# A change to a kernel

A Trainium2 kernel in raw Bass. Each change is traced through the code before it is run; then its result is given, and at the end why.

## The inputs

From the reference program:

~~~python
kernel_name = 'mk_macaron_d1_jaxref_r8_cac156'
_drawn_inputs = setup_inputs
def setup_inputs(seed: int=0):
    np.random.seed(seed)
    _w = jnp.asarray
    def _L0_attn_setup():
        import jax, jax.numpy as jnp
        import numpy as np
        B, M, D, H, K, V = (4, 256, 128, 16, 64, 64)
        key = jax.random.key(seed)
        ks = jax.random.split(key, 5)
        return {'x': jax.random.normal(ks[0], (B, M, D), dtype=jnp.float32), 'P_q': jax.random.normal(ks[1], (H, D, K), dtype=jnp.float32) * 0.02, 'P_k': jax.random.normal(ks[2], (H, D, K), dtype=jnp.float32) * 0.02, 'P_v': jax.random.normal(ks[3], (H, D, V), dtype=jnp.float32) * 0.02, 'P_o': jax.random.normal(ks[4], (H, D, V), dtype=jnp.float32) * 0.02}
    _L0_attn_in = _L0_attn_setup()
    def _L0_ffn_setup():
        import jax, jax.numpy as jnp
        import numpy as np
        B, S, H = (2, 256, 128)
        E, F, K = (64, 64, 8)
        G, TG = (8, 4)
        SCALE = 2.5
        F_SH = 64
        def _gate(x, gate_w, gate_bias):
            scores = jax.nn.sigmoid(x @ gate_w.T)
            sc = scores + gate_bias[None, :]
            T = x.shape[0]
            group_scores = jax.lax.top_k(sc.reshape(T, G, E // G), 2)[0].sum(-1)
            _, gidx = jax.lax.top_k(group_scores, TG)
            gmask = jnp.zeros((T, G), sc.dtype).at[jnp.arange(T)[:, None], gidx].set(1.0)
            smask = jnp.repeat(gmask, E // G, axis=1)
            masked = jnp.where(smask > 0, sc, -jnp.inf)
            _, tidx = jax.lax.top_k(masked, K)
            tw = jnp.take_along_axis(scores, tidx, axis=1)
            tw = tw / (tw.sum(-1, keepdims=True) + 1e-20)
            return (tidx, tw * SCALE)
        key = jax.random.key(seed)
        ks = jax.random.split(key, 9)
        def w(k, shape, fan_in):
            return jax.random.normal(k, shape, jnp.float32) / np.float32(np.sqrt(fan_in))
        return {'hidden_states': jax.random.normal(ks[0], (B, S, H), jnp.float32), 'gate_w': w(ks[1], (E, H), H), 'gate_bias': jax.random.normal(ks[2], (E,), jnp.float32) * 0.01, 'We_gate': w(ks[3], (E, H, F), H), 'We_up': w(ks[4], (E, H, F), H), 'We_down': w(ks[5], (E, F, H), F), 'Ws_gate': w(ks[6], (H, F_SH), H), 'Ws_up': w(ks[7], (H, F_SH), H), 'Ws_down': w(ks[8], (F_SH, H), F_SH)}
    _L0_ffn_in = _L0_ffn_setup()
    _d = {'L0_attn_x': _L0_attn_in['x'], 'L0_attn_P_q': _L0_attn_in['P_q'], 'L0_attn_P_k': _L0_attn_in['P_k'], 'L0_attn_P_v': _L0_attn_in['P_v'], 'L0_attn_P_o': _L0_attn_in['P_o'], 'L0_ffn_gate_w': _L0_ffn_in['gate_w'], 'L0_ffn_gate_bias': _L0_ffn_in['gate_bias'], 'L0_ffn_We_gate': _L0_ffn_in['We_gate'], 'L0_ffn_We_up': _L0_ffn_in['We_up'], 'L0_ffn_We_down': _L0_ffn_in['We_down'], 'L0_ffn_Ws_gate': _L0_ffn_in['Ws_gate'], 'L0_ffn_Ws_up': _L0_ffn_in['Ws_up'], 'L0_ffn_Ws_down': _L0_ffn_in['Ws_down']}
    _x0 = _d['L0_attn_x']
    _d['L0_attn_x'] = jax.random.normal(jax.random.fold_in(jax.random.key(seed), 1), (16, 256, 128), dtype=_x0.dtype)
    del _x0
    return _d
def setup_inputs(seed=0):
    import zlib
    import numpy as np
    out = dict(_drawn_inputs(seed))
    spreads = {}
    factors = {'L0_attn_P_q': 6.67, 'L0_attn_P_k': 8.0}
    for name, (base, spread) in spreads.items():
        noise = np.random.default_rng([zlib.crc32(name.encode()), seed]).standard_normal(out[name].shape)
        drawn = base * np.exp(spread * noise) if base else spread * noise
        out[name] = jnp.asarray(drawn.astype(out[name].dtype))
    for name, factor in factors.items():
        out[name] = (out[name] * factor).astype(out[name].dtype)
    return out
~~~

## The kernel

This version passes the check below. Parts that the changes do not touch are left out, as marked.

~~~python
from contextlib import ExitStack
from dataclasses import dataclass
import concourse.bass as bass
from concourse import mybir
F32 = mybir.dt.float32
F32R = mybir.dt.float32r
BF16 = mybir.dt.bfloat16
I32 = mybir.dt.int32
ALU = mybir.AluOpType
ACT = mybir.ActivationFunctionType
AX_X = mybir.AxisListType.X
PE_ONLY = [mybir.EngineType.PE]
POOL_ONLY = [mybir.EngineType.Pool]
P = 128
# ... lines 15 to 17 left out
NG = 8
# ... lines 19 to 22 left out
H = 16
HD = 64
SEQ = 256
# ... lines 26 to 31 left out
MASKED = -1.0e30
# ... lines 33 to 35 left out
HIDS = 4
GROUP = 16
LEAD_A = 3
SPARSE = 4
# ... lines 40 to 74 left out
def chunk_tiles(c):
    return slice(c * CT, (c + 1) * CT)
class Parts:
    pass
def persistent_buffers(ctx, nc):
    def sb(name, shape, dt=F32):
        return ctx.enter_context(nc.sbuf_tensor("r_" + name, shape, dt))
# ... lines 82 to 93 left out
    b.mask = sb("mask", [P, SPARSE, CT * E], BF16)
# ... lines 95 to 108 left out
def spacer(nc, b, spare_cleared):
    done = [0]
    def space(pool):
        if done[0] >= 1:
            pool.wait_ge(spare_cleared, done[0])
        nc.gpsimd.memset(b.spare[:, :], 0.0).then_inc(spare_cleared, 1)
        done[0] += 1
    return space
def router(ctx, nc, tag, order, w, x_all, b, x_rows, f):
    me = Parts()
    def sem(name):
        return ctx.enter_context(nc.semaphore(tag + name))
    ln_step, rstd_step, xn_turned, xT_done = sem("ln_step"), sem("rstd_step"), sem("xn_turned"), sem("xT_done")
    logits_done, score_done, route_step = sem("logits_done"), sem("score_done"), sem("route_step")
    mix_turned, mixT_done, mix_stored = sem("mix_turned"), sem("mixT_done"), sem("mix_stored")
    run_zero, count_done, count_read = sem("run_zero"), sem("count_done"), sem("count_read")
    plan_step = sem("plan_step")
    rank_done, rank_read, place_step = sem("rank_done"), sem("rank_read"), sem("place_step")
    weigh_step = sem("weigh_step")
    idx_done, scattered = sem("idx_done"), sem("scattered")
    def xn_of(r):
        return me.d.xn[:, :, :] if r.dense >= 0 else b.xk[:, r.sparse]
    def xT_of(r):
        return me.d.xT[:, r.dense % 2] if r.dense >= 0 else b.xT_s[:, :]
    def score_of(r):
        return me.d.score[:, :] if r.dense >= 0 else b.score_k[:, r.sparse, :]
    def by_tile(t, n):
        return t.rearrange("p (t n) -> p t n", n=n)
    def on_tensor(pe, misc, take_misc):
        def turn_xn(r):
            pe.wait_ge(ln_step, LN_STEPS * r.front + 3)
            take_misc(xT_done, r.front + 1)
            for j in range(CT):
                mm = nc.tensor.transpose(misc[:, j * P:(j + 1) * P], xn_of(r)[:, j, :], w["ident"][:, :])
            mm.then_inc(xn_turned, 1)
        def logits(r):
            take_misc(score_done, r.n + 1)
            for j in range(CT):
                mm = nc.tensor.matmul(misc[:, j * E:(j + 1) * E], xT_of(r)[:, j * P:(j + 1) * P], w["gw"][:, :],
                                      start=True, stop=True)
            mm.then_inc(logits_done, 1)
        def turn_mix(r):
            pe.wait_ge(route_step, steps_before(order, r.n + 1))
            take_misc(mixT_done, r.dense + 1)
            for j in range(CT // 2):
                mm = nc.tensor.transpose(misc[:, j * P:(j + 1) * P], me.d.mix[:, j * P:(j + 1) * P], w["ident"][:, :])
            mm.then_inc(mix_turned, 1)
# ... lines 156 to 162 stand in the diff
        def rank(k):
            take_misc(rank_read, k + 1)
            nc.tensor.matmul(misc[:, 0:CT * E], w["before"][:, :], b.mask[:, k, :], start=True, stop=False)
            nc.tensor.matmul(misc[:, 0:CT * E], w["ones"][:, :], b.run[:, k, :], start=False, stop=True)\
                .then_inc(rank_done, 1)
        return turn_xn, logits, turn_mix, count, rank
    def on_scalar(act, misc):
        def copy_xT(r, free=None):
            act.wait_ge(xn_turned, r.front + 1)
            if r.dense >= 2:
                act.wait_ge(*free)
            elif r.sparse >= 1:
                act.wait_ge(logits_done, r.front)
            nc.scalar.copy(xT_of(r), misc[:, :]).then_inc(xT_done, 1)
        def sigmoid(r):
            act.wait_ge(logits_done, r.front + 1)
            if r.dense >= 1:
                before = max(q.n for q in order[:r.n] if q.dense >= 0)
                act.wait_ge(route_step, steps_before(order, before + 1))
            nc.scalar.activation(score_of(r), misc[:, 0:CT * E], ACT.Sigmoid).then_inc(score_done, 1)
        def copy_mixT(r):
            act.wait_ge(mix_turned, r.dense + 1)
            if r.dense >= 1:
                act.wait_ge(mix_stored, 32 * r.dense)
            nc.scalar.copy(me.d.mixT[:, :], misc[:, 0:CHUNK // 2]).then_inc(mixT_done, 1)
        return copy_xT, sigmoid, copy_mixT
    def on_vector(dve, misc):
        tt, V = nc.vector.tensor_tensor, nc.vector
        stats, moments, rstd, hold = b.stats, b.moments, b.rstd, b.hold
        biased, kept, chosen, top8, total, inv = b.biased, b.kept, b.chosen, b.top8, b.total, b.inv
        h4, l4, h2, m2, l2, h1, m1, l1 = b.h4, b.l4, b.h2, b.m2, b.l2, b.h1, b.m1, b.l1
        gscore, rank, keep, drop = b.gscore, b.rank, b.keep, b.drop
        def v8(t):
            return t[:, :].rearrange("p (g e) -> p g e", e=E // NG)
        def by_group(t):
            return t[:, :].rearrange("p (g a) -> p g a", a=1).to_broadcast([P, CT * NG, E // NG])
# ... lines 199 to 221 left out
        def route(r, i):
            base = steps_before(order, r.n)
# ... lines 224 to 231 left out
            elif i < steps_of(r):
                dve.wait_ge(route_step, base + i)
# ... lines 234 to 285 left out
            elif r.sparse >= 0:
                k = r.sparse
                mask, run = by_tile(b.mask[:, k, :], E), by_tile(b.run[:, k, :], E)
                if i == 18:
                    ins = tt(b.mask[:, k, :], chosen[:, :], kept[:, :], ALU.not_equal)
                elif i < 22:
                    if i == 19 and k == 0:
                        dve.wait_ge(run_zero, 1)
                    ins = tt(run[:, i - 18, :], run[:, i - 19, :], mask[:, i - 19, :], ALU.add)
                elif i == 22:
                    ins = tt(b.run[:, k + 1, 0:E], run[:, 3, :], mask[:, 3, :], ALU.add)
                else:
                    return
            elif i == 18:
                ins = tt(chosen[:, :], chosen[:, :], kept[:, :], ALU.not_equal)
            elif i == 19:
                ins = tt(chosen[:, :], chosen[:, :], score, ALU.mult)
            elif i == 20:
                ins = V.tensor_reduce(total[:, :], ties, AX_X, ALU.add)
            elif i == 21:
                ins = V.tensor_scalar(total[:, :], total[:, :], 1e-20, None, ALU.add)
            elif i == 22:
                ins = V.reciprocal(inv[:, :], total[:, :])
            elif i == 23:
                ins = V.tensor_scalar(inv[:, :], inv[:, :], SCALE, None, ALU.mult)
            elif i == 24:
                ins = tt(by_tile(me.d.mix[:, :], E), ties,
                         inv[:, :].rearrange("p (t a) -> p t a", a=1).to_broadcast([P, CT, E]), ALU.mult)
            else:
                return
            ins.then_inc(route_step, 1)
        def plan(i):
            scan = b.scan
            if i > 1:
                dve.wait_ge(plan_step, i - 1)
            if i == 0:
                dve.wait_ge(count_done, 1)
                V.tensor_scalar(b.cnt_i[:, :], misc[:, 0:E], float(P - 1), None, ALU.add).then_inc(count_read, 1)
                return
            if i == 1:
                dve.wait_ge(count_read, 1)
# ... lines 327 to 333 stand in the diff
                src, dst = (i - 3) % 2, (i - 2) % 2
                ins = tt(scan[:, dst, PAD:], scan[:, src, PAD:], scan[:, src, PAD - k:PAD + E - k], ALU.add)
            elif i == 9:
                ins = tt(b.behind[:, :, :], scan[:, 0, PAD:].rearrange("p (a e) -> p a e", a=1).to_broadcast([P, CT, E]),
                         w["tile_no"][:, :].rearrange("p (t a) -> p t a", a=1).to_broadcast([P, CT, E]), ALU.is_le)
            elif i == 10:
                ins = V.tensor_reduce(b.owner[:, :], b.behind[:, :, :], AX_X, ALU.add)
            elif i == 11:
                ins = V.tensor_copy(b.ids[:, :], b.owner[:, :])
            elif i == 12:
                ins = V.tensor_scalar(b.wrap[:, :], b.owner[:, :], 0.0, float(E), ALU.is_equal, ALU.mult)
            else:
                ins = V.scalar_tensor_tensor(b.ids_high[:, :], b.owner[:, :], -1.0, b.wrap[:, :], ALU.add, ALU.add)
            ins.then_inc(plan_step, 1)
        def place(k, i):
            start = b.scan[:, 0, PAD - 1:PAD + E - 1].rearrange("p (a e) -> p a e", a=1).to_broadcast([P, CT, E])
            val, ptop = b.val[:, k, :], b.ptop[:, k]
            if i == 0:
                dve.wait_ge(rank_done, k + 1)
                dve.wait_ge(plan_step, 8)
                V.scalar_tensor_tensor(by_tile(val, E), by_tile(misc[:, 0:CT * E], E), 1.0, start, ALU.add, ALU.add)\
                    .then_inc(rank_read, 1)
            elif i == 1:
                dve.wait_ge(rank_read, k + 1)
                tt(val, val, b.mask[:, k, :], ALU.mult).then_inc(place_step, 1)
            elif i == 2:
                dve.wait_ge(place_step, 2 * k + 1)
                V.memset(b.hold[:, 3:4], 0.0)
                for t in range(CT):
                    ins = V.max(ptop[:, t, :], b.val[:, k, t * E:(t + 1) * E])
                ins.then_inc(place_step, 1)
            elif i == 3:
                dve.wait_ge(place_step, 2 * k + 2)
                V.tensor_scalar(b.idx[:, f, CT * k:CT * (k + 1), :], ptop, -1.0, None, ALU.add).then_inc(idx_done, 1)
        def weigh(k, i):
            w8, eqt = b.w8[:, f, CT * k:CT * (k + 1), :], b.eqt
# ... lines 370 to 373 left out
            if i < W_STEPS * CT:
                t, j = i // W_STEPS, i % W_STEPS
                cols = slice(t * E, (t + 1) * E)
# ... lines 377 to 463 left out
def quads(ctx, nc, tag, w, x_all, banks, b, q, x_rows, y_rows, r, chunk_of, before_banks=()):
    def sem(name):
        return ctx.enter_context(nc.semaphore(tag + name))
    A, B = (banks[0], banks[1]), (banks[2], banks[3])
    C = banks[4]
# ... lines 469 to 477 left out
    def on_tensor(pe):
        def turn(j):
# ... lines 480 to 487 left out
            for t in range(CT):
                src = b.xk[:, j, t, :] if j < SPARSE else q.xq[:, (j - SPARSE) % 3, t, :]
                mm = nc.tensor.transpose(A[j % 2][:, t * P:(t + 1) * P], src, w["ident"][:, :])
            mm.then_inc(turned, 1)
# ... lines 492 to 502 left out
        def gate_up(j):
# ... lines 504 to 508 left out
            for t in range(CT):
                wt = w["gu"][:, :, e[t], :] if j < SPARSE else \
                    w["gu"][:, :, bass.ds(e[t], 1), :].rearrange("p k a f -> p k (a f)")
                mm = nc.tensor.matmul(B[j % 2][:, t * P:(t + 1) * P], q.xqT[:, j % 2, t * P:(t + 1) * P], wt,
                                      start=True, stop=True)
            mm.then_inc(gu_done, 1)
        def turn_hid(j):
# ... lines 516 to 518 left out
            for u in range(2):
                mm = nc.tensor.transpose(C[:, u * P:(u + 1) * P], q.hid[:, j % 2, u * P:(u + 1) * P], w["ident"][:, :])
            mm.then_inc(hid_turned, 1)
        def down(j):
# ... lines 523 to 529 left out
            for t in range(CT):
                n, side = divmod(t, 2)
                rows = slice(side * F, (side + 1) * F)
                if i < 0:
                    wt = w["wd"][rows, E, :]
                elif side:
# ... lines 536 to 538 left out
                mm = nc.tensor.matmul(ends[:, side, n, :], q.hidT[rows, j % 2, n, :], wt,
                                      start=True, stop=True)
            mm.then_inc(y_done, 1)
# ... lines 542 to 577 left out
    def on_vector(dve):
# ... lines 579 to 585 left out
        def take_y(j):
            dve.wait_ge(y_done, j + 1)
            if j < SPARSE:
                x = x_all[:, chunk_tiles(chunk_of[j]), :].rearrange("p (n s) d -> p s n d", s=2)
                for side in range(2):
                    ins = nc.vector.scalar_tensor_tensor(x[:, side], ends[:, side], 0.5, x[:, side],
# ... lines 592 to 644 left out
def quad_buffers(ctx, nc, tag):
    def sb(name, shape, dt=F32):
        return ctx.enter_context(nc.sbuf_tensor(tag + name, shape, dt))
# ... lines 648 to 653 left out
def dense_buffers(ctx, nc, tag, b):
    def sb(name, shape, dt=F32):
        return ctx.enter_context(nc.sbuf_tensor(tag + name, shape, dt))
# ... lines 657 to 662 left out
def dense(ctx, nc, tag, w, x_all, gate_bank, up_bank, acc, misc, d, mix_rows, r, routes, ready=None, split=None, before_banks=()):
    def sem(name):
        return ctx.enter_context(nc.semaphore(tag + name))
# ... lines 666 to 677 left out
    def on_tensor(pe, take_misc):
        def up(g):
# ... lines 680 to 687 left out
            experts = slice(2 * p, 2 * p + rows // F)
# ... lines 689 to 698 left out
        def down(g):
# ... lines 700 to 707 left out
            mm = nc.tensor.matmul(acc[:, :], w["wd"][0:rows, 2 * p, :], d.hid[0:rows, g % HIDS, :],
                                  start=(p == 0), stop=(p == PAIRS))
            if p == PAIRS:
                mm.then_inc(chunk_done, 1)
        def turn_y(c):
            pe.wait_ge(yT_done, c + 1)
            take_misc(x_updated, c + 1)
            for j in range(CT):
                mm = nc.tensor.transpose(misc[:, j * P:(j + 1) * P], d.yT[:, j * P:(j + 1) * P], w["ident"][:, :])
            mm.then_inc(y_turned, 1)
# ... lines 718 to 800 left out
def row_norm(ctx, nc, w, x_all):
    TB = SEQ // P
    def sb(name, shape, dt=F32):
        return ctx.enter_context(nc.sbuf_tensor("n_" + name, shape, dt))
    def sem(name):
        return ctx.enter_context(nc.semaphore("n_" + name))
# ... lines 807 to 814 left out
    def row_tiles(b):
        return slice(b * TB, (b + 1) * TB) if isinstance(b, int) else bass.ds(b * TB, TB)
    def on_tensor(pe, bank):
        def turn_row():
            for j in range(TB):
                mm = nc.tensor.transpose(bank[:, j * P:(j + 1) * P], xn[:, j, :], w["ident"][:, :])
            mm.then_inc(xn_turned, 1)
        return turn_row
    def on_scalar(act, bank):
        def xT_high(n, side):
            act.wait_ge(xn_turned, n + 1)
            nc.scalar.copy(xT_hi[:, side, :], bank[:, 0:SEQ]).then_inc(xT_hi_done, 1)
        return xT_high
    def on_vector(dve, bank):
# ... lines 829 to 846 left out
        def xT_low(n, side):
            dve.wait_ge(xT_hi_done, n + 1)
            nc.vector.tensor_tensor(xT_lo[:, side, :], bank[:, 0:SEQ], xT_hi[:, side, :].bitcast(F32),
# ... lines 850 to 868 left out
def attention(nc, w, x_all, banks, psum, rows, b, mix_rows, y_rows, first, second, gathered, added):
    TB = SEQ // P
    NB = x_all.shape[1] // TB
    QUADS = H // 4
    STEPS = NB * QUADS
    PER_CHUNK = CHUNK // SEQ
# ... lines 875 to 878 left out
    scores = [[psum[2 * pair + h] for h in range(2)] for pair in range(2)]
# ... lines 880 to 883 left out
    with ExitStack() as ctx:
        def sb(name, shape, dt=F32):
            return ctx.enter_context(nc.sbuf_tensor("a_" + name, shape, dt))
        def sem(name):
            return ctx.enter_context(nc.semaphore("a_" + name))
        qT = sb("qT", [P, 2, 2, SEQ])
        kT = sb("kT", [P, 2, 2, SEQ])
        v = sb("v", [P, 2, TB, 4 * HD])
# ... lines 892 to 918 left out
        def front_score(b_):
            half = b_ * TB % CT
            scores = second.d.score[:, :] if b_ >= SPARSE * PER_CHUNK else b.score_k[:, b_ // PER_CHUNK, :]
            return scores[:, half * E:(half + TB) * E]
# ... lines 923 to 930 left out
        def row_tiles(b):
            return slice(b * TB, (b + 1) * TB) if isinstance(b, int) else bass.ds(b * TB, TB)
# ... lines 933 to 939 left out
        def _(pe):
# ... lines 941 to 944 left out
            def front_turn(b_):
                pe.wait_ge(c_ln, LN_STEPS * b_ + 3)
                take_k(c_xT, b_ + 1)
                for j in range(TB):
                    mm = nc.tensor.transpose(k_bank[:, j * P:(j + 1) * P],
                                             front_xn(b_, j), w["ident"][:, :])
                mm.then_inc(c_turned, 1)
            def front_logits(b_):
                pe.wait_ge(c_xT, b_ + 1)
                take_k(c_exp, b_ + 1)
                for j in range(TB):
                    mm = nc.tensor.matmul(k_bank[:, j * E:(j + 1) * E], front_xT_of(b_)[:, j * P:(j + 1) * P], w["gw"][:, :],
                                          start=True, stop=True)
                mm.then_inc(c_logits, 1)
# ... lines 959 to 980 left out
            def project_qk(c, k, a):
                s, b = at(c, k)
                side, quad = k // QUADS % 2, k % QUADS
                xh, xl = xT_hi[:, side, :], xT_lo[:, side, :]
# ... lines 985 to 991 left out
                kind = ("pq", "pk")[a]
                for pair in range(2):
                    cols = slice((2 * quad + pair) * P, (2 * quad + pair + 1) * P)
                    o = (q_bank, k_bank)[a][:, pair * SEQ:(pair + 1) * SEQ]
                    hi, lo = w[kind + "_hi"][:, cols], w[kind + "_lo"][:, cols]
                    nc.tensor.matmul(o, hi, xh, start=True, stop=False)
                    nc.tensor.matmul(o, lo, xh, start=False, stop=False)
                    mm = nc.tensor.matmul(o, hi, xl, start=False, stop=True)
                mm.then_inc(proj_done, 1)
            def project_v(c, k):
                s, _ = at(c, k)
                side, quad = k // QUADS % 2, k % QUADS
                xh, xl = xT_hi[:, side, :], xT_lo[:, side, :]
                if not (isinstance(c, int) and c == 0 and k < 1):
                    pe.wait_ge(v_read, s)
                if not (isinstance(c, int) and c == 0 and k < 2):
                    pe.wait_ge(oT_done, s - 1)
                cols = slice(quad * 4 * HD, (quad + 1) * 4 * HD)
                hi, lo = w["pv_hi"][:, cols], w["pv_lo"][:, cols]
                for j in range(TB):
                    o = v_bank[:, j * SEQ:(j + 1) * SEQ]
                    t = slice(j * P, (j + 1) * P)
                    nc.tensor.matmul(o, xh[:, t], hi, start=True, stop=False)
                    nc.tensor.matmul(o, xh[:, t], lo, start=False, stop=False)
                    mm = nc.tensor.matmul(o, xl[:, t], hi, start=False, stop=True)
                mm.then_inc(proj_done, 1)
            def score(c, k, pair):
                s, _ = at(c, k)
                i = k % 2
                if pair == 0:
                    pe.wait_ge(q_read, s + 1)
                    pe.wait_ge(k_read, s + 1)
                if not (isinstance(c, int) and c == 0 and k < 1):
                    pe.wait_ge(exp_done, 2 * s - 1 + pair)
                for rows_q, cols_k, cols in ((slice(0, P), slice(0, P), slice(0, P)),
                                             (slice(P, SEQ), slice(0, SEQ), slice(P, NPB))):
                    for h in range(2):
# ... lines 1029 to 1037 stand in the diff
                pe.wait_ge(normed, 2 * s + (1 if g == 0 else 2))
                if g == 0 and live:
                    pe.wait_ge(q_read, s + 2)
                elif g == 1 and live:
                    pe.wait_ge(k_read, s + 2)
                elif g == 2:
                    pe.wait_ge(probT_done, 3 * s + 1)
                elif not (isinstance(c, int) and c == 0 and k == 0):
                    pe.wait_ge(probT_done, 3 * s - g)
                bank = turn_bank[g]
                for j in range(4):
                    n = 4 * g + j
                    mm = nc.tensor.transpose(bank[:, j * P:(j + 1) * P], prob[:, n * P:(n + 1) * P],
                                             w["ident"][:, :])
                mm.then_inc(prob_turned, 1)
            def weigh_values(c, k, live, last):
                s, _ = at(c, k)
                i = k % 2
                pe.wait_ge(v_read, s + 2 if live else s + 1)
                pe.wait_ge(oT_done, s)
                for pair in range(2):
                    pe.wait_ge(probT_done, 3 * s + 2 + pair)
                    for kb in range(2):
                        for h in range(2):
                            hh = 2 * pair + h
                            cols = slice(hh * NPB + kb * SEQ, hh * NPB + (SEQ if kb == 0 else NPB))
                            mm = nc.tensor.matmul(o_bank[h * HD:(h + 1) * HD, pair * SEQ + kb * P:(pair + 1) * SEQ],
                                                  v[:, i, kb, hh * HD:(hh + 1) * HD], probT[:, cols],
                                                  start=(kb == 0), stop=(kb == 1))
                mm.then_inc(o_done, 1)
            def output(c, k, last):
                s, b = at(c, k)
                quad = k % QUADS
                pe.wait_ge(oT_done, s + 1)
                if quad == 0:
                    pe.wait_ge(yT_done, b)
                    if not (isinstance(c, int) and c == 0 and k < LEAD_A):
# ... lines 1075 to 1077 left out
                for pair in range(2):
                    n = 2 * quad + pair
                    mm = nc.tensor.matmul(acc[:, 0:SEQ], w["po"][:, n * P:(n + 1) * P],
                                          oT[:, k % 2, pair, :], start=(n == 0), stop=(n == 2 * QUADS - 1))
                mm.then_inc(out_done, 1)
            def turn_y(c, k):
                s, b = at(c, k)
                pe.wait_ge(yT_done, b)
                for j in range(TB):
                    mm = nc.tensor.transpose(acc[:, SEQ + j * P:SEQ + (j + 1) * P], yT[:, j * P:(j + 1) * P],
                                             w["ident"][:, :])
                mm.then_inc(y_turned, 1)
# ... lines 1090 to 1117 left out
        def _(act):
# ... lines 1119 to 1128 left out
            def exps(c, k):
# ... lines 1130 to 1133 left out
                for pair in range(2):
                    act.wait_ge(bias_done, 2 * s + pair + 1)
                    for h in range(2):
                        o = (2 * pair + h) * NPB
                        nc.scalar.activation(prob[:, o:o + P], scores[pair][h][:, 0:P], ACT.Exp,
                                             bias=bias[:, i, pair, 0, h:h + 1], scale=HD ** -0.5,
                                             accum_out=mass[:, i, pair, 0, h:h + 1])
                        e = nc.scalar.activation(prob[:, o + P:o + NPB], scores[pair][h][:, P:NPB], ACT.Exp,
                                                 bias=bias[:, i, pair, 1, h:h + 1], scale=HD ** -0.5,
                                                 accum_out=mass[:, i, pair, 1, h:h + 1])
# ... lines 1144 to 1202 left out
        def _(dve):
# ... lines 1204 to 1226 left out
            def front_sigmoid(b_):
# ... lines 1228 to 1230 left out
                done = (c_half, second.score_done)[b_ % 2]
                V.reciprocal(front_score(b_), front_score(b_)).then_inc(done, 1)
# ... lines 1233 to 1251 left out
            def normalise(c, k, pair):
                s, _ = at(c, k)
                i = k % 2
                dve.wait_ge(exp_done, 2 * s + pair + 1)
                nc.vector.reciprocal(inv[:, i, pair, :, :], mass[:, i, pair, :, :]).then_inc(inv_done, 1)
                dve.wait_ge(inv_done, 2 * s + pair + 1)
                for h in range(2):
                    o = (2 * pair + h) * NPB
                    for late, (a, b) in enumerate(((o, o + P), (o + P, o + NPB))):
                        m = nc.vector.tensor_scalar(prob[:, a:b], prob[:, a:b],
                                                    inv[:, i, pair, late, h:h + 1], None, ALU.mult)
# ... lines 1263 to 1270 left out
            def maxima(c, k, pair):
                s, _ = at(c, k)
                i = k % 2
                dve.wait_ge(scores_done, 2 * s + pair + 1)
                both = banks[:, 2 * pair * 512:(2 * pair + 2) * 512].rearrange("p (h n) -> p h n", h=2)
                nc.vector.tensor_reduce(top[:, i, pair, 0, :], both[:, :, 0:P], AX_X, ALU.max)
                nc.vector.tensor_reduce(top[:, i, pair, 1, :], both[:, :, P:NPB], AX_X, ALU.max)\
                    .then_inc(top_step, 1)
                dve.wait_ge(top_step, 2 * s + pair + 1)
                nc.vector.tensor_scalar(bias[:, i, pair, :, :], top[:, i, pair, :, :], -HD ** -0.5, None,
# ... lines 1281 to 1366 left out
        at = g - (PLACE_AT + 1 + PLACE_GAP * k)
        if at == 0:
            yield "place", k, range(PLACE_STEPS)
        at = g - (WEIGH_AT + WEIGH_STEPS * k)
        if 0 <= at < WEIGH_STEPS:
            yield "weigh", k, range(at, at + 1)
def ffn_first(nc, w, x_all, psum, b, mix_rows, x_rows, y_rows, zero, r, rows, x, dr):
# ... lines 1374 to 1378 left out
    with ExitStack() as ctx:
        def sem(name):
            return ctx.enter_context(nc.semaphore("f1_" + name))
        with ExitStack() as room:
            d = dense_buffers(room, nc, "f1_", b)
            gw_raw = room.enter_context(nc.sbuf_tensor("f1_gw_raw", [E, D], F32))
            landing = room.enter_context(nc.sbuf_tensor("f1_landing", [P, 3, H * HD], F32))
# ... lines 1386 to 1393 left out
        const_step, ident_ready, earlier_ready = (
            sem(n) for n in ("const_step", "ident_ready", "earlier_ready"))
        zeroed, misc_rows = sem("zeroed"), Misc()
        attn = ("pq", "pk", "pv")
        def load_gate_up(eng, j):
            e = slice(j * GROUP, (j + 1) * GROUP)
# ... lines 1400 to 1411 left out
        def _(pe):
# ... lines 1413 to 1415 left out
            slot, quad = dn.on_tensor(pe, take_misc), qd.on_tensor(pe)
            def turn_po(i):
# ... lines 1418 to 1420 left out
                for j in range(4):
                    mm = nc.tensor.transpose(misc[:, j * P:(j + 1) * P], w["po"][:, (4 * i + j) * P:(4 * i + j + 1) * P],
                                             w["ident"][:, :])
                mm.then_inc(weight_turned, 1)
            pe.wait_ge(ident_ready, 1)
            pe.wait_ge(gw_landed, 16)
            nc.tensor.transpose(acc[:, 0:E], gw_raw[:, :], w["ident"][0:E, 0:E]).then_inc(weight_turned, 1)
# ... lines 1428 to 1456 left out
        def _(act):
# ... lines 1458 to 1481 left out
            act.wait_ge(const_step, 5)
# ... lines 1483 to 1531 left out
                        if g == at + T_APPLY:
                            ln_apply(q_)
                    if PLAN_AT <= g < PLAN_AT + 5:
                        for i in range(3 * (g - PLAN_AT), min(3 * (g - PLAN_AT) + 3, PLAN_STEPS)):
                            plan(i)
                    for what, k, steps in place_steps(g):
                        for i in steps:
                            (place if what == "place" else weigh)(k, i)
                slot(g, between)
                for i in SPLIT_AT.get(g, ()):
                    weight_low(i)
            for j in range(QUAD_STEPS):
                quad(j)
                if j == ROW_AT:
                    row_moments(0)
                if j == ROW_AT + 2:
                    row_apply(0)
                if j == ROW_AT + 4:
                    row_low(0, 0)
        @block.gpsimd
        def _(pool):
            rstd_of, dispatch = r.on_gpsimd(pool)
            nc.gpsimd.memset(w["ident"][:, :], 0.0).then_inc(const_step, 1)
            pool.wait_ge(const_step, 1)
            nc.gpsimd.affine_select(out=w["ident"][:, :], in_=w["ident"][:, :], compare_op=ALU.not_equal,
                                    fill=1.0, base=0, pattern=[[-1, P]], channel_multiplier=1).then_inc(ident_ready, 1)
            nc.gpsimd.memset(w["minus_half"][:, :], -0.5).then_inc(const_step, 1)
            nc.gpsimd.memset(w["eps"][:, :], LN_EPS).then_inc(const_step, 1)
            pool.wait_ge(const_step, 3)
            rstd_of(FIRST[0])
            earlier = w["earlier"][:, :].rearrange("p (g h) -> p g h", g=NG)
            nc.gpsimd.memset(w["earlier"][:, :], 1.0).then_inc(const_step, 1)
            pool.wait_ge(const_step, 4)
            nc.gpsimd.affine_select(out=earlier, in_=earlier, compare_op=ALU.is_gt, fill=0.0, base=0,
                                    pattern=[[1, NG], [-1, NG]], channel_multiplier=0).then_inc(earlier_ready, 1)
            nc.gpsimd.memset(zero[:, :], 0.0).then_inc(const_step, 1)
            nc.gpsimd.memset(b.scan[:, :, 0:PAD], 0.0)
# ... lines 1569 to 1586 stand in the diff
                    rstd_of(waiting.pop(0))
                if i == 0:
                    pool.wait_ge(zeroed, 16 * len(CLEAR_AT))
                dispatch(range(4 * i, 4 * i + 4))
            copy_high = qd.on_gpsimd(pool)
            pool.wait_ge(dn.x_updated, DENSE)
            for i in range(QUADS_R):
                copy_high(i)
                if i == ROW_AT + 1 - SPARSE:
                    rows.on_gpsimd(pool)(0)
        @block.sync
        def _(sp):
            store_mix = r.on_sync(sp, mix_rows)
            spread, quad = dn.on_sync(sp, store_mix), qd.on_sync(sp)
            def load_down(j):
                e = slice(j * GROUP, (j + 1) * GROUP)
                sp.dma_start(w["wd"][0:F, e, :], dr["wd"][e].rearrange("e f h -> f e h")).then_inc(experts_landed[j], 16)
                n = min(GROUP, E - 1 - j * GROUP)
                e = slice(j * GROUP, j * GROUP + n)
                sp.dma_start(w["wd"][F:P, e, :], dr["wd"][e.start + 1:e.stop + 1].rearrange("e f h -> f e h"))\
                    .then_inc(experts_landed[j], 16)
                if n < GROUP:
                    sp.dma_start(w["wd"][F:P, E - 1, :], dr["wd"][0]).then_inc(experts_landed[j], 16)
            def load_tiles(a, b_, landed):
                sp.dma_start(x_all[:, a:b_, :], x[:, a:b_, :]).then_inc(landed, 16)
            def load_shared():
                sp.dma_start(w["gu"][:, 0, E, :], dr["sg"]).then_inc(shared_landed, 16)
                sp.dma_start(w["gu"][:, 1, E, :], dr["su"]).then_inc(shared_landed, 16)
                for side in range(2):
                    sp.dma_start(w["wd"][side * F:(side + 1) * F, E, :], dr["sd"]).then_inc(shared_landed, 16)
            def load_po():
                sp.dma_start(w["po"][:, :].rearrange("d (h v) -> d h v", v=HD), dr["po"].rearrange("h d v -> d h v"))\
                    .then_inc(po_landed, 16)
            def load_attention(i):
                sp.dma_start(landing[:, i, :].rearrange("d (h k) -> d h k", k=HD),
                             dr[attn[i]].rearrange("h d k -> d h k")).then_inc(attn_landed[i], 16)
            load_tiles(0, CT, x_first)
# ... lines 1624 to 1652 left out
            for side in range(YBUFS):
                sp.wait_ge(qd.y_stored[side], 16 * len(range(side, QUADS_R, YBUFS)))
SECOND_AT = {5: 6, 7: 2 * SLOTS + 1}
Q_AT = 6
C_FROM = SLOTS + 6
STORE_AFTER = {(1, 7): 0, (2, 4): 1, (3, 1): 2, (3, 6): 3}
def ffn_second(nc, w, x_all, psum, b, mix_rows, x_rows, y_rows, r, out, dispatched, gathered, added):
# ... lines 1660 to 1663 left out
    with ExitStack() as ctx:
        def sem(name):
            return ctx.enter_context(nc.semaphore("f2_" + name))
# ... lines 1667 to 1678 left out
        def _(pe):
            take_misc = misc_rows.taker(pe)
            turn_xn, logits, turn_mix, count, rank = r.on_tensor(pe, misc, take_misc)
            slot, quad = dn.on_tensor(pe, take_misc), qd.on_tensor(pe)
# ... lines 1683 to 1735 left out
        def _(dve):
# ... lines 1737 to 1743 left out
            def dense_slot(g, drain=False):
                def between():
# ... lines 1746 to 1757 left out
                    for t in range(SPARSE * CT):
                        part = g - (C_FROM + (11 * t) // 2)
                        if part in (0, 1):
                            add(t, range(4 * part, 4 * part + 4), chunk_of)
# ... lines 1762 to 1778 left out
        def _(pool):
# ... lines 1780 to 1789 left out
            for side in range(YBUFS):
                pool.wait_ge(qd.y_stored[side], 16 * len(range(side, QUADS_R, YBUFS)))
# ... lines 1792 to 1798 left out
            store_mix = r.on_sync(sp, mix_rows)
            spread, quad = dn.on_sync(sp, store_mix), qd.on_sync(sp)
            def store_x(c, sem_, value):
                sp.wait_ge(sem_, value)
                sp.dma_start(out[:, chunk_tiles(c), :], x_all[:, chunk_tiles(c), :]).then_inc(stored, 16)
            for n in range(GROUPS):
                spread(0, n)
            spread(1, 0)
            spread(1, 1)
            store_x(dense_of[0].chunk, dn.x_updated, 1)
            for i in range(QUADS_R + STORE_LAG):
                quad(i)
            for c in range(1, DENSE):
                for n in range(GROUPS):
                    if c > 1 or n >= 2:
                        spread(c, n)
                    if (c, n) in STORE_AFTER:
                        k = STORE_AFTER[c, n]
                        store_x(chunk_of[k], comb.added, comb.added_before + TOPK * CT * (k + 1))
                    if c > 1 and n == 2:
                        store_x(dense_of[c - 1].chunk, dn.x_updated, c)
            store_x(dense_of[-1].chunk, dn.x_updated, DENSE)
            sp.wait_ge(stored, 16 * (DENSE + SPARSE))
def macaron(nc, x, P_q, P_k, P_v, P_o, gate_w, gate_bias, We_gate, We_up, We_down, Ws_gate, Ws_up, Ws_down, out):
    B, M, _ = x.shape
    tiles = B * M // P
    dr = {"pq": P_q, "pk": P_k, "pv": P_v, "po": P_o, "gw": gate_w, "wg": We_gate, "wu": We_up, "wd": We_down,
          "sg": Ws_gate, "su": Ws_up, "sd": Ws_down,
          "gb": gate_bias.rearrange("(a e) -> a e", a=1).to_broadcast([P, E])}
    x_v = x.rearrange("b (t p) d -> p (b t) d", p=P)
    out_v = out.rearrange("b (t p) d -> p (b t) d", p=P)
    mix_rows = [nc.dram_tensor(f"mix_rows{i}", (E, CHUNK), F32, kind="Internal").ap() for i in range(DENSE)]
    x_rows = nc.dram_tensor("x_rows", (ROWS, D), F32, kind="Internal").ap()
    y_rows = nc.dram_tensor("y_rows", (ROWS, D), F32, kind="Internal").ap()
    with ExitStack() as ctx:
        def sb(name, shape, dt=F32):
            return ctx.enter_context(nc.sbuf_tensor(name, shape, dt))
# ... lines 1836 to 1842 stand in the diff
        w["padded"] = ctx.enter_context(nc.semaphore("padded"))
        gathered = [ctx.enter_context(nc.semaphore(f"gathered{i}")) for i in range(GBUFS)]
        added = ctx.enter_context(nc.semaphore("added"))
        banks = ctx.enter_context(nc.psum_tensor("banks", [P, 8 * 512], F32))
        psum = [banks[:, i * 512:(i + 1) * 512] for i in range(8)] + [banks[:, 5 * 512:7 * 512]]
        b = persistent_buffers(ctx, nc)
        b.space = spacer(nc, b, ctx.enter_context(nc.semaphore("spare_cleared")))
        first = router(ctx, nc, "r1_", FIRST, w, x_all, b, x_rows, 0)
        second = router(ctx, nc, "r2_", SECOND, w, x_all, b, x_rows, 1)
        with ExitStack() as early:
            for kind in ("pq", "pk", "pv"):
                for part in ("_hi", "_lo"):
                    w[kind + part] = early.enter_context(nc.sbuf_tensor(kind + part, [P, H * HD], F32R))
            w["po"] = early.enter_context(nc.sbuf_tensor("po", [P, H * HD], F32))
            rows = row_norm(early, nc, w, x_all)
            with nc.sbuf_tensor("zero", [P, CHUNK], F32) as zero:
                ffn_first(nc, w, x_all, psum, b, mix_rows, x_rows, y_rows, zero, first, rows, x_v, dr)
            attention(nc, w, x_all, banks, psum, rows, b, mix_rows, y_rows, first, second, gathered, added)
        ffn_second(nc, w, x_all, psum, b, mix_rows, x_rows, y_rows, second, out_v, SCATTER_STEP * (tiles // (SEQ // P) * (H // 4) - A_DISPATCH),
                   gathered, added)
_INS = ["L0_attn_x", "L0_attn_P_q", "L0_attn_P_k", "L0_attn_P_v", "L0_attn_P_o", "L0_ffn_gate_w", "L0_ffn_gate_bias",
        "L0_ffn_We_gate", "L0_ffn_We_up", "L0_ffn_We_down", "L0_ffn_Ws_gate", "L0_ffn_Ws_up", "L0_ffn_Ws_down"]
def kernel(**inputs):
    import numpy as _np
    import concourse.bacc as _bacc
    from concourse import mybir as _mybir
    from concourse.bass_utils import run_bass_kernel_spmd as _run
    nc = _bacc.Bacc("TRN2", target_bir_lowering=False, num_devices=1)
    arrays, args = {}, []
    for name in _INS:
        a = _np.ascontiguousarray(inputs[name])
        arrays[f"in_{name}"] = a
        args.append(nc.dram_tensor(f"in_{name}", a.shape, _mybir.dt.from_np(a.dtype), kind="ExternalInput").ap())
    x = arrays["in_L0_attn_x"]
    out = nc.dram_tensor("out_0", x.shape, _mybir.dt.from_np(x.dtype), kind="ExternalOutput").ap()
    macaron(nc, *args, out)
    r = _run(nc, [arrays], core_ids=[0])
    return r.results[0]["out_0"]
~~~

## The check

Each version is built for the chip and then run in the instruction-level simulator with its race detector on. The run must end, and the outputs must be finite and agree with the reference within bounds. A version can fail by a data race, a semaphore race, a deadlock, NaN or inf, wrong values, a read of memory that it has not written, or a refusal by the build. The simulator fills memory that was never written with NaN and refuses most reads of bytes that still belong to an earlier tile. The race detector takes semaphore waits and drains, with what follows from them, as order. Queue order serves between TensorE's matmuls and transposes, except in the row-tile case below; on another engine it does not order a compute instruction's write after an earlier compute instruction's read, whatever the distance. It also counts as data races, when nothing orders them, two engines on one PSUM bank and 32-partition quadrant, reads included; two matmuls from different row tiles of one tiling mode into one bank and quadrant; and two Pool instructions in which different Q7 cores both read or both write the same 16 partitions, the cores being counted from each operand's start partition. A wait on an engine's compute instruction covers its earlier compute instructions. Most reads of SBUF or PSUM bytes last written under another tensor's name are refused, padding included.

## Change 1, to the kernel above

~~~diff
--- before.py
+++ after.py
@@ -156,7 +156,7 @@
         def count():
             last = max(r.n for r in order if r.sparse >= 0)
             pe.wait_ge(route_step, steps_before(order, last + 1))
-            pe.wait_ge(w["padded"], 1)
+            pe.wait_ge(w["padded"], 4)
             take_misc(count_read, 1)
             nc.tensor.matmul(misc[:, 0:E], w["ones"][:, :], b.run[:, SPARSE, 0:E], start=True, stop=True)\
                 .then_inc(count_done, 1)
@@ -327,7 +327,7 @@
                 ins = V.tensor_scalar(b.cnt_p[:, :], b.cnt_i[:, :], 7, 7, ALU.logical_shift_right,
                                       ALU.logical_shift_left)
             elif i == 2:
-                dve.wait_ge(w["padded"], 1)
+                dve.wait_ge(w["padded"], 4)
                 ins = V.tensor_copy(scan[:, 0, PAD:], b.cnt_p[:, :])
             elif i < 9:
                 k = 1 << (i - 3)
@@ -1029,9 +1029,12 @@
                         side_rows = slice(h * HD, (h + 1) * HD)
                         nc.tensor.matmul(scores[pair][h][:, cols], qT[side_rows, i, pair, rows_q],
                                          kT[side_rows, i, pair, cols_k], start=(cols.start == 0), stop=False)
-                for h in range(2):
-                    diagonal = scores[pair][h][:, :].rearrange("p (a n) -> p a n", a=2)[:, :, 0:P]
-                    mm = nc.tensor.matmul(diagonal, w["ident_b"][:, :], w["mask"][:, :], start=False, stop=True)
+                for part in range(2):
+                    for h in range(2):
+                        side_rows = slice(h * HD, (h + 1) * HD)
+                        diagonal = scores[pair][h][:, :].rearrange("p (a n) -> p a n", a=2)[:, :, 0:P]
+                        mm = nc.tensor.matmul(diagonal, w["ident_b"][side_rows, part, :], w["mask"][side_rows, part, :],
+                                              start=False, stop=(part == 1))
                 mm.then_inc(scores_done, 1)
             def turn_prob(c, k, g, live):
                 s, _ = at(c, k)
@@ -1569,18 +1572,26 @@
             nc.gpsimd.memset(w["ones"][:, :], 1.0)
             nc.gpsimd.memset(w["before"][:, :], 1.0).then_inc(const_step, 1)
             nc.gpsimd.iota(w["tile_i"][:, :], [[P, CT]], base=0, channel_multiplier=CHUNK).then_inc(const_step, 1)
-            nc.gpsimd.memset(w["mask"][:, :], 0.0).then_inc(const_step, 1)
-            nc.gpsimd.memset(w["ident_b"][:, :], 0.0).then_inc(const_step, 1)
+            nc.gpsimd.memset(w["mask"][:, :, :], 0.0).then_inc(const_step, 1)
+            nc.gpsimd.memset(w["ident_b"][:, :, :], 0.0).then_inc(const_step, 1)
             pool.wait_ge(const_step, 9)
             nc.gpsimd.affine_select(out=w["before"][:, :], in_=w["before"][:, :], compare_op=ALU.is_gt, fill=0.0,
-                                    base=0, pattern=[[1, P]], channel_multiplier=-1)
-            nc.gpsimd.tensor_copy(w["tile_no"][:, :], w["tile_i"][:, :])
-            mask = w["mask"][:, :].rearrange("p (a b) -> p a b", a=2)
-            nc.gpsimd.affine_select(out=mask, in_=mask, compare_op=ALU.is_ge, fill=MASKED, base=0,
-                                    pattern=[[0, 2], [-1, P]], channel_multiplier=1)
-            nc.gpsimd.affine_select(out=w["ident_b"][:, :], in_=w["ident_b"][:, :], compare_op=ALU.not_equal,
-                                    fill=1.0, base=0, pattern=[[-1, P]], channel_multiplier=1)\
-                .then_inc(w["padded"], 1)
+                                    base=0, pattern=[[1, P]], channel_multiplier=-1).then_inc(const_step, 1)
+            nc.gpsimd.tensor_copy(w["tile_no"][:, :], w["tile_i"][:, :]).then_inc(const_step, 1)
+            pool.wait_ge(const_step, 11)
+            done = 11
+            for side in range(2):
+                for part in range(2):
+                    mask = w["mask"][side * HD:(side + 1) * HD, part, :].rearrange("p (a b) -> p a b", a=2)
+                    nc.gpsimd.affine_select(out=mask, in_=mask, compare_op=ALU.is_ge, fill=MASKED, base=part * HD,
+                                            pattern=[[0, 2], [-1, P]], channel_multiplier=1).then_inc(const_step, 1)
+                    pool.wait_ge(const_step, done + 1)
+                    ident = w["ident_b"][side * HD:(side + 1) * HD, part, :]
+                    nc.gpsimd.affine_select(out=ident, in_=ident, compare_op=ALU.not_equal, fill=1.0, base=part * HD,
+                                            pattern=[[-1, P]], channel_multiplier=1)\
+                        .then_inc(w["padded"], 1)
+                    done += 1
+                    pool.wait_ge(w["padded"], 2 * side + part + 1)
             waiting = list(FIRST[1:])
             for i, slot_ in enumerate(SCATTER_AT):
                 while waiting and FIRST_AT[waiting[0].n] < slot_:
@@ -1836,7 +1847,7 @@
         x_all = sb("x_all", [P, tiles, D])
         w = {"gu": sb("gu", [P, 2, E + 1, F]), "wd": sb("wd", [P, E + 1, D])}
         w["gw"], w["bias"], w["ident"] = sb("gw", [P, E]), sb("gate_bias", [P, E]), sb("ident", [P, P])
-        w["ident_b"], w["mask"] = sb("ident_b", [P, P], BF16), sb("mask", [P, 2 * P], BF16)
+        w["ident_b"], w["mask"] = sb("ident_b", [P, 2, P], BF16), sb("mask", [P, 2, 2 * P], BF16)
         w["ones"], w["before"] = sb("ones", [P, P], BF16), sb("before", [P, P], BF16)
         w["earlier"], w["minus_half"], w["eps"] = sb("earlier", [P, E]), sb("minus_half", [P, CT]), sb("eps", [P, CT])
         w["tile_i"], w["tile_no"] = sb("tile_i", [P, CT], I32), sb("tile_no", [P, CT])
~~~

### Trace

1. The hunks in the diff's order.
- `count()`: PE's wait on `w["padded"]` goes from 1 to 4.
- `plan(2)`: VectorE's wait on `w["padded"]` goes from 1 to 4.
- `score`: the two closing K=128 mask matmuls become four K=64 ones, over `part` and `h`, into the `scores[pair][h]` banks. `scores_done` stays on the last.
- Pool setup: the memsets take 3-D views. `before` and `tile_no` now increment `const_step`. Eight selects on 64 partitions replace two on 128, with waits on `const_step` and `padded`.
- Allocation: `ident_b` becomes [P, 2, P] and `mask` [P, 2, 2P], both BF16.

2. The setup counts. On Pool, `const_step` is raised by the memsets of `ident` (1), `minus_half` (2), `eps` (3), `earlier` (4) and `zero` (5). Then come `before` (6), `iota` (7), `mask` (8) and `ident_b` (9), so `wait_ge(const_step, 9)` can be met. The `before` select gives 10 and `tile_no` gives 11, so `wait_ge(const_step, 11)` is met, with `done = 11`.

3. The loop by hand.
- side 0, part 0: mask select to 12, wait 12; ident select raises `padded` to 1; `done` = 12; wait for 2*0+0+1 = 1.
- side 0, part 1: 13, wait 13; `padded` 2, wait 2.
- side 1, part 0: `done` is 13, so 14 and wait 14; `padded` 3, wait 2*1+0+1 = 3.
- side 1, part 1: 15, wait 15; `padded` 4, wait 4.

No wait in this stretch depends on another engine. The consumers' 4 is reached exactly by the fourth ident select, so these counts leave no deadlock.

4. Can a wait be met by the wrong increment? Each `padded` increment is issued only after Pool has waited for the previous one, and both consumers ask for the final value. New increments 10 to 15 of `const_step` come after the wait for 9. ScalarE's `act.wait_ge(const_step, 5)` is below all of them. Any other `const_step` waiter is in lines left out.

5. Do different Q7 cores meet on the same partitions? With cores counted from the operand's start, a select on partitions 64-127 runs on cores 0-3, while the memset of those partitions ran on cores 4-7. The Trainium skill's GPSIMD page says that consecutive Pool instructions do not order one core against another and asks for a semaphore wait. The memsets of `mask` and `ident_b` are behind the wait for 9. Everything up to `tile_no`, the earlier `scan` and `ones` memsets included, is behind the wait for 11. Inside the loop every select is followed by a wait on its own increment, including the last, by `pool.wait_ge(w["padded"], 4)`. The later `rstd_of` and `dispatch` therefore begin after the half-partition selects. No pair is left open.

6. Are the bytes written before use? The memsets cover all 128 partitions and both parts. For mask the selected view is [64, 2, 128] with pattern `[[0, 2], [-1, P]]`, and for ident [64, 128] with `[[-1, P]]`; the shapes agree. Both parts on both sides are selected, so all four blocks of each tensor are filled. `tile_no` and `before` are still covered for their consumers, because they precede `padded` 4 on the Pool queue and behind waits.

7. What values result? Taking the channel index as local to the operand, ident part `a` gets 1 where 64a + p - m = 0, so m = 64a + p. Mask part `a` keeps 0 where 64a + p - j >= 0, and gets -1e30 elsewhere. The matmul yields out[m, n] = sum over p of ident[p, m] * mask[p, n]. Part 0 adds causal rows 0-63 and zeros on rows 64-127; part 1 adds rows 64-127. With p=0, a=1: output row 64 masks j > 64, as it should. With p=63, a=1: row 127 masks nothing. Zero times -1e30 is zero, so no NaN arises. Each row receives its mask once.

8. What if the channel index were absolute? Then side 1 would have 64a + 64 + p, and head 1 would be wrong. The code's `base=part * HD`, the same for both sides, requires the local reading. The Trainium skill does not say for this instruction. The check's own counting of cores from each operand's start partition agrees with local numbering: a core numbers its lanes from the operand's start. This remains the main doubt about values.

9. PSUM row tiles. The Q·K matmuls use `side_rows` = 0-63 for h=0 and 64-127 for h=1, into `scores[pair][0]` and `scores[pair][1]`, which are `psum[2 * pair]` and `psum[2 * pair + 1]`: separate banks. The new matmuls take the same `side_rows` for the same `h`. Bank 0 is touched only by row tile 0 and bank 1 only by row tile 64; likewise 2 and 3 for pair 1. The issue order is h=0 part 0, h=1 part 0, h=0 part 1, h=1 part 1, so neighbours from different row tiles have different banks, and one bank's writes share a row tile, where queue order serves.

10. Accumulation bits. The first score matmul has `start=True` on columns 0-127 and clears the bank's bits over all four quadrants. The second, `start=False`, overwrites columns 128-383 and sets their bits. The `diagonal` view is columns 0-127 and 256-383, all with bits set, so both mask parts add. `stop=(part == 1)` ends the group at the last one; the Trainium skill's PSUM page says the last-matmul flag has no effect on hardware.

11. Does `scores_done` cover all four? It sits on h=1, part 1. The last h=0 matmul is on the other row tile, just before it. The TensorE page states that matmuls complete in program order, and that one increment on the last tile's matmul is sound. The wait also covers the engine's earlier instructions. `maxima` waits `scores_done` before reading both banks, and the count per pair is unchanged. The next overwrite of a bank still waits on `exp_done`.

12. Operand legality. `w["ident_b"][side_rows, part, :]` is bf16 [64, 128] and `w["mask"][side_rows, part, :]` is bf16 [64, 256]. Both start at the same partition, 0 or 64. The output has 256 columns over 128 partitions inside one bank. Other users of the two tensors would need the new rank; none appears in the printed lines.

13. Space grows by 256 + 512 = 768 bytes per partition. The total cannot be formed from the printed lines.

14. Weighing. Counts, core ordering, row tiles, bits and the mask algebra all hold on the printed lines. The riskiest new accesses are the side-1 selects on partitions 64-127, closed by `pool.wait_ge(const_step, 11)` and the wait after every select. Residual doubts are the channel origin of `affine_select` and the unseen space total. The forecast is a pass.

Verdict before the run: it passes the check (chance of passing: 85 in 100).

### Result

The version passed the check. It also gave the right result on a Trainium2 chip.

## Why change 1 passed

A near version failed with a data race:

~~~text
RaceCondition: Serialization hazard (Pool instruction with Q7 core 4 reading SBUF partitions 64-79 then Pool instruction with Q7 core 0 reading SBUF partitions 64-79): the earlier instruction is Pool instruction #22 and engine Pool is only synchronized with Pool instructions through #20 when the current instruction issues; two Q7 cores both reading, or both writing, the same 16 SBUF partitions at the same time can corrupt data and hang the Pool engine (seen on trn2 hardware). Make the Pool engine wait for the earlier instruction's completion before it issues the current one.
Earlier instruction:
[cut]
~~~

From that version to this one (the hunks that bear on the fault; 2 others are left out):

~~~diff
--- before.py
+++ after.py
@@ -1577,15 +1577,20 @@
             pool.wait_ge(const_step, 9)
             nc.gpsimd.affine_select(out=w["before"][:, :], in_=w["before"][:, :], compare_op=ALU.is_gt, fill=0.0,
-                                    base=0, pattern=[[1, P]], channel_multiplier=-1)
-            nc.gpsimd.tensor_copy(w["tile_no"][:, :], w["tile_i"][:, :])
+                                    base=0, pattern=[[1, P]], channel_multiplier=-1).then_inc(const_step, 1)
+            nc.gpsimd.tensor_copy(w["tile_no"][:, :], w["tile_i"][:, :]).then_inc(const_step, 1)
+            pool.wait_ge(const_step, 11)
+            done = 11
             for side in range(2):
                 for part in range(2):
                     mask = w["mask"][side * HD:(side + 1) * HD, part, :].rearrange("p (a b) -> p a b", a=2)
                     nc.gpsimd.affine_select(out=mask, in_=mask, compare_op=ALU.is_ge, fill=MASKED, base=part * HD,
-                                            pattern=[[0, 2], [-1, P]], channel_multiplier=1)
+                                            pattern=[[0, 2], [-1, P]], channel_multiplier=1).then_inc(const_step, 1)
+                    pool.wait_ge(const_step, done + 1)
                     ident = w["ident_b"][side * HD:(side + 1) * HD, part, :]
-                    ins = nc.gpsimd.affine_select(out=ident, in_=ident, compare_op=ALU.not_equal, fill=1.0,
-                                                  base=part * HD, pattern=[[-1, P]], channel_multiplier=1)
-            ins.then_inc(w["padded"], 1)
+                    nc.gpsimd.affine_select(out=ident, in_=ident, compare_op=ALU.not_equal, fill=1.0, base=part * HD,
+                                            pattern=[[-1, P]], channel_multiplier=1)\
+                        .then_inc(w["padded"], 1)
+                    done += 1
+                    pool.wait_ge(w["padded"], 2 * side + part + 1)
             waiting = list(FIRST[1:])
             for i, slot_ in enumerate(SCATTER_AT):
~~~

The riskiest access is the first side-1 select. It reads `w["mask"][side * HD:(side + 1) * HD, part, :]` at partitions 64-127, and its cores are counted from partition 64, so core 0 reads partitions 64-79. The last full-width Pool work before it, the `before` select and the `tile_no` copy, starts at partition 0 and uses core 4 there.

Two cores reading the same 16 partitions need a completion wait between the instructions; that rule comes from the message, and the GPSIMD page agrees that consecutive Pool instructions are no barrier between cores. Here both instructions increment `const_step`, and `pool.wait_ge(const_step, 11)` completes them before any select of the loop starts.

The near version has neither increments nor that wait. Its last wait before the loop is for 9, on the `ident_b` memset, and the message says Pool is synchronized only through #20 while #22 is still open. Two instructions after that memset comes the `tile_no` copy, so #22 is likely that copy, and the current instruction likely the first side-1 mask select.

In the kernel before the change the selects cover all 128 partitions from 0, so core 4 served 64-79 in them. At the other end, the last `pool.wait_ge(w["padded"], 2 * side + part + 1)` stands before the later Pool work; a version without only that wait was not run.

The trace in hindsight. The forecast was right. Step 5 decided it: it counted cores from the operand's start, named cores 0-3 against 4-7 on partitions 64-127, and closed the risk with the wait for 11 and the waits after each select. Step 8's open doubt is settled: the right result on the chip fits only a channel index local to the operand, since an absolute one would spoil head 1. Step 13's unseen total is settled by the build, which took the 768 extra bytes. Step 4's other `const_step` waiters and step 12's other users of the two tensors rested on left-out lines.

To carry over. When a full-width Pool instruction is split into ones that start at partition 64, check that a completion wait separates them from full-width Pool instructions on the same partitions, both before and after, even where the tensors differ.
